# A change to a kernel

A Trainium2 kernel in raw Bass. Each change is traced through the code before it is run; then its result is given, and at the end why.

## The inputs

From the reference program:

~~~python
kernel_name = 'mk_hybrid_d1_jaxref_r8_850f54'
~~~

The reference program's inputs, by name, type and shape:

~~~text
L0_attn_a_x: float32 [2, 1024, 128]
L0_attn_a_norm_w: float32 [128]
L0_attn_a_in_w: float32 [512, 128]
L0_attn_a_in_b: float32 [512]
L0_attn_a_dwa_k: float32 [256, 1, 4]
L0_attn_a_dwa_b: float32 [256]
L0_attn_a_A: float32 [256, 16]
L0_attn_a_Bm: float32 [16, 256]
L0_attn_a_sym_k: float32 [256, 1, 9]
L0_attn_a_sym_b: float32 [256]
L0_attn_a_pw_w: float32 [256, 256]
L0_attn_a_pw_b: float32 [256]
L0_attn_a_ha_w: float32 [128, 256]
L0_attn_a_ha_b: float32 [128]
L0_attn_a_hb_w: float32 [128, 256]
L0_attn_a_hb_b: float32 [128]
L0_attn_a_fuse_w: float32 [256, 256]
L0_attn_a_fuse_b: float32 [256]
L0_attn_a_out_w: float32 [128, 256]
L0_attn_a_out_b: float32 [128]
L0_attn_b_qkv_w: float32 [384, 128]
L0_attn_b_qkv_b: float32 [384]
L0_attn_b_out_w: float32 [128, 128]
L0_attn_b_out_b: float32 [128]
L0_ffn_fast_b: float32 [16, 16]
L0_ffn_w_fc: float32 [512, 128]
L0_ffn_w_proj: float32 [128, 512]
L0_ffn_u: float32 [512, 16]
L0_ffn_v: float32 [16, 128]
L0_ffn_gate: float32 []
~~~

## The kernel

This version passes the check below. Parts that the changes do not touch are left out, as marked.

~~~python
import itertools
from contextlib import ExitStack
import concourse.bass as bass
from concourse import mybir
F32 = mybir.dt.float32
F32R = mybir.dt.float32r
ALU = mybir.AluOpType
ACT = mybir.ActivationFunctionType
AX = mybir.AxisListType
P = 128
B, L, D = 2, 1024, 128
NT = B * L // P
BT = L // P
CH = 512
NCH = B * L // CH
TC = CH // P
DI = 2 * D
KC = DI // P
DS = 16
DC = 4
KS = 9
PAD = 4
LP = L + 2 * PAD
HID = 512
KH = HID // P
RANK = 16
H, HD = 16, 8
QH = 4
GQ = H // QH
NQ = B * GQ
PARTS = 2
RJ = 2
HALF = 64
SHIFT_ROW = HALF - PARTS
NBUF = 3
NV = 2
VW = 32
VPAD = 16
VB = VPAD + VW
EPS_LN, EPS_RMS = 1e-5, 1e-6
SCALE = float(HD) ** -0.5
NI = 2 * NQ
NR = 3
NPB = 4
EBANKS = (0, 1, 3)
O_BANK = 2
MBANKS = ((4, 5), (6, 7))
HT = QH * TC
NU = NI * HT
LEAD = 8
TURN_MAX_AT = 2
TURN_O_AT = 2
COPY_O_AFTER = 2
HEADS = (2, 3, 0, 1)
LAST_HEAD = 1
LATE_HEADS = (2, 0, 3, 1)
LATE_EBANKS = (4, 5)
def has_units(hn, s):
    return HT * (hn + 1) + LEAD + 2 * s < NU
def heads(hn, s):
    return HEADS if has_units(hn, s) else LATE_HEADS
def plan():
    e, m = itertools.count(), itertools.count()
    exps, turned_max, units, turned_o = {}, {}, {}, {}
    for u in range(HT + LEAD):
        if u == HT + TURN_MAX_AT:
            turned_max[0] = next(e)
        units[u] = next(m)
    for hn in range(NI):
        for s in range(BT):
            u = HT * (hn + 1) + LEAD + 2 * s
            if u % HT == TURN_MAX_AT and hn + 1 < NI:
                turned_max[hn + 1] = next(e)
            if s == TURN_O_AT and hn % 2 == 0 and hn:
                turned_o[hn // 2 - 1] = next(m)
            for j in heads(hn, s):
                exps[hn, s, j] = next(e)
            if u < NU:
                units[u], units[u + 1] = next(m), next(m)
    turned_o[NQ - 1] = next(m)
    return exps, turned_max, units, turned_o
E_EXP, E_TURN_MAX, M_UNIT, M_TURN_O = plan()
E_LATE = E_EXP[NI - 2, (NU - HT * (NI - 1) - LEAD) // 2 + 1, LATE_HEADS[0]]
AMONG = 4
ON_ACT = ((2, 2), (2, 3))
PROJECT_AT = (2, 3)
SHIFT = 16 * PARTS * 2
LOADS = 16 * 2 * PARTS * 2
LATE_LOADS = 16 * PARTS * 2
STORED = 16 * 2 * PARTS
IN_B, SYM_B, DWA_B, PW_B, HA_B, HB_B, FU_B, NORM, BQ, BK, SYM_X = 0, 4, 6, 8, 10, 11, 12, 14, 15, 16, 17
QD = P // 4
NVEC = SYM_X + 4
ROW_B = 2 * P + KC * DS
TURN_MIX, TURN_F1, TURN_QKV, TURN_F2 = (NCH * i for i in range(4))
TOK_MIX, TOK_F1, TOK_V, TOK_AO, TOK_F2 = [0, 1, 2, 3], [4, 5, 8, 9], [6, 7, 10, 11], [12, 13, 14, 15], [16, 17, 18, 19]
VAR0 = (0, 2, 2 + NCH, 2 + 2 * NCH)
WIDE_IN = 0
IN_ORDER = [(0, 2), (0, 3), (1, 2), (1, 3), (0, 0), (0, 1), (1, 0), (1, 1)]
WIDE_Y = WIDE_IN + 4 * NCH
WIDE_F1 = WIDE_Y + KC * NCH
WBX_READY, CB_READY, WP_READY = 16, 19, 21
Y_BANKS = (2, 3, 4, 5, 6, 0, 1, 7)
CONV_BANKS = (0, 1, 6, 7)
WIDE_F2 = WIDE_F1 + KH * NCH
QK_BANKS = ((2, 3), (4, 5), (2, 3), (2, 3))
def e_bank(slot):
    if slot < E_LATE:
        return EBANKS[slot % len(EBANKS)]
    at = (slot - E_LATE) % (len(EBANKS) + len(LATE_EBANKS))
    return EBANKS[(E_LATE + at) % len(EBANKS)] if at < len(EBANKS) else LATE_EBANKS[at - len(EBANKS)]
def m_banks(slot):
    return MBANKS[slot % 2]
def turn_bank(i):
    return 0 if i == TURN_QKV + NCH - 1 else i % 2
def tok_bank(i):
    return 1 if i in (TOK_F1[3], TOK_V[2], TOK_V[3]) else 6 + i % 2
def build(nc, ins, out):
    x_d, norm_w, in_w, in_b, dwa_k, dwa_b, A_d, Bm_d, sym_k, sym_b, pw_w, pw_b, ha_w, ha_b, hb_w, hb_b, \
        fuse_w, fuse_b, out_w, out_b, qkv_w, qkv_b, ao_w, ao_b, fb_d, wfc_d, wproj_d, u_d, v_d, gate_d = ins
    ctx = ExitStack()
    with ctx:
        def sb(name, shape, dt=F32):
            return ctx.enter_context(nc.sbuf_tensor(name, shape, dt))
        def sem(name):
            return ctx.enter_context(nc.semaphore(name))
# ... lines 127 to 148 left out
        ident = sb("ident", [P, P])
# ... lines 150 to 153 left out
        ob_T = sb("ob_T", [P, ROW_B + NVEC])
# ... lines 155 to 180 left out
        hT = sb("hT", [P, B * L])
# ... lines 182 to 192 left out
        v_tok = us[:, :, :].rearrange("p b l -> p (b l)")[:, 0:NT * H * HD].rearrange("p (i d) -> p i d", i=NT)
# ... lines 194 to 206 left out
        qk_s = [attn_f[:, 0:2 * PARTS * CH], gate_f[:, NR * CH:(NR + 2 * PARTS) * CH]]
        qk_s = [b.rearrange("p (w i c) -> p w i c", w=2, i=PARTS) for b in qk_s]
# ... lines 209 to 217 left out
        ps = [ctx.enter_context(nc.psum_tensor(f"ps{i}", [P, 2 * CH], F32)) for i in range(4)]
        def bank(i):
            return ps[i // 2][:, i % 2 * CH:(i % 2 + 1) * CH]
        def pair(i):
            return ps[i // 2][:, :]
        q_scr = nc.dram_tensor("q_scr", [PARTS, B, 2, 2 * GQ * HD, RJ, CH], F32, kind="Internal").ap()
        k_scr = nc.dram_tensor("k_scr", [PARTS, B, 2 * GQ * HD, RJ, 2, CH], F32, kind="Internal").ap()
# ... lines 225 to 235 left out
        turn_mm, turned = sem("turn_mm"), sem("turned")
        wide_mm, wide_read = sem("wide_mm"), sem("wide_read")
        tok_mm, tok_read = sem("tok_mm"), sem("tok_read")
        u_mm, u_read, conv_done, silu_done = sem("u_mm"), sem("u_read"), sem("conv_done"), sem("silu_done")
        taps_mm, taps_silu = sem("taps_mm"), sem("taps_silu")
        sq_ready = sem("sq_ready")
        part0_ready = sem("part0_ready")
        qk_mm, qk_read, coef_ready = sem("qk_mm"), sem("qk_read"), sem("coef_ready")
# ... lines 244 to 249 left out
        m_mm, m_read, nm_ready, shift_split = sem("m_mm"), sem("m_read"), sem("nm_ready"), sem("shift_split")
# ... lines 251 to 262 left out
            def load_x(c):
                sp.dma_start(x[:, TC * c:TC * c + TC, :], x_src[:, TC * c:TC * c + TC, :]).then_inc(s_x[c], 16)
# ... lines 265 to 284 left out
            def store_parts(c):
                b, half = divmod(c, 2)
                for w, scr in ((0, q_scr[:, b, half, :, :, :]), (1, k_scr[:, b, :, :, half, :])):
                    sp.wait_ge(qk_read, 2 * c + w + 1)
                    for i in range(PARTS):
                        sp.dma_start(scr[i, :, :, :].rearrange("x j t -> (x j) t"),
                                     qk_s[c % 2][:, w, i, :]).then_inc(scr_done[c % 2], 16)
            def load_k(n):
                b, g = divmod(n, GQ)
                for a in range(2):
                    rows = slice((a * GQ + g) * HD, (a * GQ + g + 1) * HD)
                    for i in range(PARTS):
                        at = a * HALF + i * PARTS * HD
                        src = k_scr[:, b, rows, :, :, :].rearrange("i d j h t -> d i (j h t)")
                        dst = kt[n % NBUF][at:at + PARTS * HD, :, :, :].bitcast(F32)
                        sp.dma_start(dst.rearrange("x j h t -> x (j h t)"), src).then_inc(qk_in[n % NBUF], 16)
            def load_q(n, half):
                b, g = divmod(n, GQ)
                landed = (qk_in, q1_in)[half][n % NBUF]
                for a in range(2):
                    rows = slice((a * GQ + g) * HD, (a * GQ + g + 1) * HD)
                    for i in range(PARTS):
                        at = a * HALF + i * PARTS * HD
                        src = q_scr[i, b, half, rows, :, :].rearrange("d j t -> d (j t)")
                        dst = qt[n % NBUF][at:at + PARTS * HD, half, :, :].bitcast(F32)
                        sp.dma_start(dst.rearrange("x j t -> x (j t)"),
                                     src.unsqueeze(1).broadcast_to([HD, PARTS, RJ * CH])).then_inc(landed, 16)
            def load_quad(n):
                load_k(n)
                load_q(n, 0)
                load_q(n, 1)
            def load_shift(hn):
                sp.wait_ge(shift_split, hn + 1)
                n, half = divmod(hn, 2)
                for a in range(2):
                    for i in range(PARTS):
                        at = a * HALF + SHIFT_ROW + i
                        dst = qt[n % NBUF][at:at + 1, half, :, :].bitcast(F32)
                        sp.dma_start(dst.rearrange("a j (k p) -> a (j k) p", p=P),
                                     nm_s[a * HT // 2:(a + 1) * HT // 2, i, :]).then_inc(shift_in, 16)
# ... lines 325 to 400 left out
            def bias_rows(c):
                tiles = slice(TC * c, TC * (c + 1))
                pool.wait_ge(xn_ready, NCH * 2 + c + 1)
                pool.tensor_tensor(x[:, tiles, :], x[:, tiles, :],
                                   aob_bc[:, :].unsqueeze(1).broadcast_to([P, TC, D]), ALU.add).then_inc(ao_biased, 1)
            pool.wait_ge(tok_read, TOK_V[-1] + 1)
            def quad_v(n):
                b, g = divmod(n, GQ)
                if n >= NV:
                    pool.wait_ge(pv_mm, 2 * BT * (n - NV + 1))
                src = v_tok[:, b * BT:(b + 1) * BT, :].rearrange("p c (j g d) -> p g c j d", g=GQ, d=HD)
                pool.tensor_copy(v4[n % NV][:, :, :, VPAD:VPAD + HD], src[:, g, :, :, :]).then_inc(v4_ready, 1)
            def split_shift(hn):
                pool.wait_ge(nm_ready, hn + 1)
                pool.tensor_tensor(nm_s[:, 1, :], nm[:, :], nm_s[:, 0, :], ALU.subtract).then_inc(shift_split, 1)
# ... lines 416 to 427 left out
        def _(act):
# ... lines 429 to 434 left out
            act.dma_start(vec_n[SYM_X:SYM_X + 4, :].rearrange("r (c i) -> r c i", c=NCH), sym_x).then_inc(s_vec, 16)
            def root(f, lo, hi, k=0):
                act.activation(small[:, f, k + 1, lo:hi], small[:, f, k, lo:hi], ACT.Sqrt).then_inc(std_ready, 1)
            def turn_copy(i):
                c = i % NCH
                act.wait_ge(turn_mm, i + 1)
                act.activation(hT[:, c * CH:(c + 1) * CH], bank(turn_bank(i)), ACT.Copy).then_inc(turned, 1)
            def ev(k, dst, src, func=ACT.Copy, **kw):
                act.wait_ge(setup_mm, k)
                act.activation(dst, src, func, **kw).then_inc(setup_ev, 1)
            def flat(w):
                return w[:, :, :].rearrange("p m o -> p (m o)")
            def first_std(b):
                act.wait_ge(var_ready, b + 1)
                tiles = slice(BT * b, BT * (b + 1))
                act.activation(small[:, 0, 2:4, tiles], small[:, 0, 0:2, tiles], ACT.Sqrt).then_inc(std_ready, 1)
            def sent_in(b, at):
                q, m = IN_ORDER[at]
                i = WIDE_IN + b * len(IN_ORDER) + at
                act.wait_ge(wide_mm, i + 1)
                src, bias = bank(2 + i % 4), vcol[:, IN_B + m:IN_B + m + 1]
                if m < KC:
                    act.activation(gate[:, b, m, q * CH:(q + 1) * CH], src, ACT.Sigmoid,
                                   bias=bias).then_inc(wide_read, 1)
                else:
                    act.activation(val[:, b, m - KC, PAD + q * CH:PAD + (q + 1) * CH], src, ACT.Identity,
                                   bias=bias).then_inc(wide_read, 1)
            first_std(0)
            act.wait_ge(s_norm, 16)
# ... lines 464 to 479 left out
            def silu(b):
                act.wait_ge(conv_done, 2 * (b + 1))
                act.activation(acc[:, b, 0, :], acc[:, b, 0, :], ACT.Silu).then_inc(silu_done, 1)
# ... lines 483 to 511 left out
            for i in range(2):
                act.wait_ge(setup_mm, 14)
                act.activation(wbx_T[:, 2 * i:2 * i + 2, :].rearrange("p r o -> p (r o)"), bank(i),
                               ACT.Copy).then_inc(setup_ev, 1)
            silu(1)
            ev(15, v3[:, :], bank(7)[:, 0:1], ACT.Identity, bias=vcol[:, HA_B:HA_B + 1])
# ... lines 518 to 522 left out
            ev(18, fc_T[:, :], bank(3))
            def stds(f, c):
                act.wait_ge(var_ready, VAR0[f] + c + 1)
                root(f, TC * c, TC * (c + 1))
            def first_parts(c):
                for w in range(2):
                    act.wait_ge(qk_mm, 2 * c + w + 1)
                    if c >= 2:
                        act.wait_ge(scr_done[c % 2], STORED * (c // 2))
                    act.activation(qk_s[c % 2][:, w, 0, :].bitcast(F32R), bank(QK_BANKS[c][w]), ACT.Identity,
                                   bias=ob_T[:, ROW_B + BQ + w:ROW_B + BQ + w + 1]).then_inc(part0_ready, 1)
            def rectify(c, wide0, sq0):
                for m in range(KH):
                    i, n = wide0 + KH * c + m, KH * c + m
                    act.wait_ge(wide_mm, i + 1)
                    if sq0 + n >= NR:
                        act.wait_ge(sq_ready, sq0 + n - NR + 1)
                    act.activation(relu[:, n % NR, :], bank(2 + i % 4), ACT.Relu).then_inc(wide_read, 1)
            def rectify_square(c):
                for m in range(KH + 1):
                    if m < KH:
                        n = KH * c + m
                        act.wait_ge(wide_mm, WIDE_F1 + n + 1)
                        act.wait_ge(sq_ready, n - NR + 1)
                        act.activation(relu[:, n % NR, :], bank(2 + (WIDE_F1 + n) % 4), ACT.Relu).then_inc(wide_read, 1)
                    if m:
                        n = KH * c + m - 1
                        act.wait_ge(wide_read, WIDE_F1 + n + 1)
                        if m == 1:
                            act.wait_ge(sq_ready, KH * c)
                            act.wait_ge(tok_mm, TOK_F1[c - 2] + 1)
                        act.activation(r2_buf[:, c % 2, m - 1, :], relu[:, n % NR, :], ACT.Square).then_inc(sq_ready, 1)
            def normed(f, c, k):
                act.wait_ge(coef_ready, k)
                for i in range(TC * c, TC * (c + 1)):
                    ins = act.activation(h[:, i, :], x[:, i, :], ACT.Identity, scale=small[:, f, 2, i:i + 1],
                                         bias=small[:, f, 3, i:i + 1])
                ins.then_inc(xn_ready, 1)
            stds(1, 0)
            stds(1, 1)
            turn_copy(TURN_F1)
            stds(1, 2)
            turn_copy(TURN_F1 + 1)
            rectify(0, WIDE_F1, 0)
            stds(1, 3)
            rectify(1, WIDE_F1, 0)
            turn_copy(TURN_F1 + 2)
            turn_copy(TURN_F1 + 3)
            stds(2, 0)
            stds(2, 1)
            rectify_square(2)
            turn_copy(TURN_QKV)
            turn_copy(TURN_QKV + 1)
            first_parts(0)
            first_parts(1)
            rectify_square(3)
            stds(2, 2)
            normed(2, 2, 1)
            turn_copy(TURN_QKV + 2)
            stds(2, 3)
            normed(2, 3, 2)
            first_parts(2)
            turn_copy(TURN_QKV + 3)
            first_parts(3)
            def negate(hn):
                act.wait_ge(e_mm, E_TURN_MAX[hn] + 1)
                if hn:
                    act.wait_ge(shift_in, hn * SHIFT)
                src = bank(e_bank(E_TURN_MAX[hn]))[0:HT, 0:P]
                act.activation(nm[:, :], src, ACT.Copy, scale=-1.0)
                act.activation(nm_s[:, 0, :].bitcast(F32R), src, ACT.Copy, scale=-1.0).then_inc(e_read, 1)
                act.wait_ge(e_read, E_TURN_MAX[hn] + 1)
                act.sem_inc(nm_ready, 1)
            def copy_o(n):
                act.wait_ge(pv_mm, (n + 1) * 2 * BT)
                if n:
                    act.wait_ge(m_mm, M_TURN_O[n - 1] + 1)
                act.activation(o_sb[:, :], bank(O_BANK), ACT.Copy).then_inc(o_copied, 1)
            negate(0)
            for i in range(2):
# ... lines 603 to 630 left out
        def _(dve):
            steps = [0]
            def settled(ins):
                steps[0] += 1
                ins.then_inc(dve_step, 1)
                dve.wait_ge(dve_step, steps[0])
# ... lines 637 to 649 left out
            def chunk_stats(f, c):
                stats(f, TC * c, TC * (c + 1))
            def norm(f, c):
                lo, hi = TC * c, TC * (c + 1)
                dve.wait_ge(std_ready, VAR0[f] + c + 1)
                settled(dve.reciprocal(small[:, f, 2, lo:hi], small[:, f, 1, lo:hi]))
                settled(dve.scalar_tensor_tensor(out=small[:, f, 3, lo:hi], in0=mv[:, f, lo:hi, 0], scalar=-1.0,
                                                 in1=small[:, f, 2, lo:hi], op0=ALU.mult, op1=ALU.mult))
                if (f, c) in ON_ACT:
                    dve.sem_inc(coef_ready, 1)
                    return
                for i in range(lo, hi):
                    ins = dve.tensor_scalar(h[:, i, :], x[:, i, :], small[:, f, 2, i:i + 1],
                                            small[:, f, 3, i:i + 1], ALU.mult, ALU.add)
                    if i == hi - 1:
                        ins.then_inc(xn_ready, 1)
            def x_stats(c):
                dve.wait_ge(s_x[c], 16)
                for i in range(TC * c, TC * (c + 1)):
                    dve.bn_stats(st[:, 0, i, :], x[:, i, :]).then_inc(dve_step, 1)
                steps[0] += TC
            def x_vars(b):
                lo, hi = BT * b, BT * (b + 1)
                dve.wait_ge(dve_step, steps[0])
                for i in range(lo, hi):
                    dve.bn_aggr(mv[:, 0, i, :], st[:, 0, i, :]).then_inc(dve_step, 1)
                steps[0] += BT
                dve.wait_ge(dve_step, steps[0])
                settled(dve.tensor_scalar(small[:, 0, 0, lo:hi], mv[:, 0, lo:hi, 1], EPS_LN, None, ALU.add))
                dve.scalar_tensor_tensor(out=small[:, 0, 1, lo:hi], in0=small[:, 0, 0, lo:hi], scalar=EPS_RMS,
                                         in1=mv[:, 0, lo:hi, 1], op0=ALU.mult, op1=ALU.add).then_inc(var_ready, 1)
            def x_coefs(b):
                lo, hi = BT * b, BT * (b + 1)
                dve.wait_ge(std_ready, b + 1)
                settled(dve.reciprocal(small[:, 0, 4:6, lo:hi], small[:, 0, 2:4, lo:hi]))
                settled(dve.scalar_tensor_tensor(out=small[:, 0, 7, lo:hi], in0=mv[:, 0, lo:hi, 0], scalar=-1.0,
                                                 in1=small[:, 0, 5, lo:hi], op0=ALU.mult, op1=ALU.mult))
            def x_norm(c):
                for i in range(TC * c, TC * (c + 1)):
                    ins = dve.tensor_scalar(h[:, i, :], x[:, i, :], small[:, 0, 5, i:i + 1],
                                            small[:, 0, 7, i:i + 1], ALU.mult, ALU.add)
                ins.then_inc(xn_ready, 1)
# ... lines 692 to 737 left out
            def gated(m):
                for c in range(NCH):
                    b, q = divmod(c, 2)
                    dve.wait_ge(wide_mm, WIDE_Y + NCH * m + c + 1)
                    dve.scalar_tensor_tensor(out=gate[:, b, m, q * CH:(q + 1) * CH], in0=bank(Y_BANKS[NCH * m + c]),
                                             scalar=cb[:, m:m + 1], in1=gate[:, b, m, q * CH:(q + 1) * CH],
                                             op0=ALU.add, op1=ALU.mult).then_inc(wide_read, 1)
            def mixed(c):
                dve.wait_ge(tok_mm, TOK_MIX[c] + 1)
                dve.wait_ge(xr_ready, TC * (c + 1))
                add_tokens(TOK_MIX, c, xr)
            def add_tokens(tok, c, base):
                tiles = slice(TC * c, TC * (c + 1))
                dve.tensor_tensor(x[:, tiles, :].rearrange("p i d -> p (i d)"), bank(tok_bank(tok[c])),
                                  base[:, tiles, :].rearrange("p i d -> p (i d)"), ALU.add).then_inc(tok_read, 1)
            dve.wait_ge(setup_ev, 4)
            for b in range(B):
                dve.wait_ge(wide_read, WIDE_IN + 8 * b + 4)
                conv(b, [(0, 0, CH), (0, CH, CH)])
            dve.wait_ge(s_w_tern, 16 * 2)
# ... lines 758 to 778 left out
            dve.tensor_tensor(tern_fc[:, :, :].rearrange("p m d -> p (m d)"),
                              tern_fc[:, :, :].rearrange("p m d -> p (m d)"), tern_lo[:, :],
                              ALU.subtract).then_inc(tern_ready, 1)
            dve.tensor_tensor(tern_pr[:, :], tern_pr[:, :], tern_pl[:, :], ALU.subtract).then_inc(tern_ready, 1)
            dve.wait_ge(setup_ev, CB_READY)
            gated(0)
            gated(1)
            def squares(c, wide0, tok):
                for m in range(KH):
                    i = wide0 + KH * c + m
                    dve.wait_ge(wide_read, i + 1)
                    if c >= 2 and m == 0:
                        dve.wait_ge(tok_mm, tok[c - 2] + 1)
                    r = relu[:, (KH * c + m) % NR, :]
                    dve.tensor_tensor(r2_buf[:, c % 2, m, :], r, r, ALU.mult).then_inc(sq_ready, 1)
            def take_tokens(tok, c):
                dve.wait_ge(tok_mm, tok[c] + 1)
                add_tokens(tok, c, x)
            def qkv_out(c):
                tiles = slice(TC * c, TC * (c + 1))
                for w in range(2):
                    dve.wait_ge(part0_ready, 2 * c + w + 1)
                    dve.scalar_tensor_tensor(out=qk_s[c % 2][:, w, 1, :].bitcast(F32R), in0=bank(QK_BANKS[c][w]),
                                             scalar=ob_T[:, ROW_B + BQ + w:ROW_B + BQ + w + 1], in1=qk_s[c % 2][:, w, 0, :],
                                             op0=ALU.add, op1=ALU.subtract).then_inc(qk_read, 1)
                dve.wait_ge(tok_mm, TOK_V[c] + 1)
                dve.tensor_tensor(v_tok[:, tiles, :], bank(tok_bank(TOK_V[c])).rearrange("p (i d) -> p i d", d=D),
                                  bv_bc[:, :].unsqueeze(1).broadcast_to([P, TC, D]), ALU.add).then_inc(tok_read, 1)
            def mix_stats(c):
                dve.wait_ge(tok_read, TOK_MIX[c] + 1)
                chunk_stats(1, c)
            mixed(0)
# ... lines 811 to 814 left out
            mixed(2)
            norm(1, 1)
            mix_stats(2)
            mixed(3)
            norm(1, 2)
            mix_stats(3)
            def unit_max(u):
                item, x = divmod(u, HT)
                c, jj, a = x // 4, x // 2 % 2, x % 2
                lo, _ = m_banks(M_UNIT[u])
                if x == 0 and item >= 2:
                    dve.wait_ge(e_mm, E_TURN_MAX[item - 2] + 1)
                dve.wait_ge(m_mm, M_UNIT[u] + 1)
                at = (2 * a + jj) * TC + c
                dve.tensor_reduce(mx[:, item % 2, at:at + 1], pair(lo), AX.X, ALU.max).then_inc(m_read, 1)
            def norm_o(n):
                dve.wait_ge(m_mm, M_TURN_O[n] + 1)
                o = bank(m_banks(M_TURN_O[n])[0]).rearrange("p (c j f w) -> p c j f w", c=TC, j=QH, f=2)
                dve.reciprocal(o_rc[:, :, :, :], o[:, :, :, :, HD]).then_inc(rc_ready, 1)
                dve.wait_ge(rc_ready, n + 1)
                dst = attn[:, n, :, :].rearrange("p d (j c) -> p c j d", j=QH)
                for f in range(2):
                    ins = dve.tensor_tensor(dst[:, TC * f:TC * (f + 1), :, :], o[:, :, :, f, 0:HD],
                                            o_rc[:, :, :, f].unsqueeze(3).broadcast_to([P, TC, QH, HD]), ALU.mult)
                ins.then_inc(m_read, 1)
            def flatten(c, quads):
                b, q = divmod(c, 2)
                dst = h[:, TC * c:TC * (c + 1), :].rearrange("p d (j g w) -> p g d j w", j=QH, g=GQ)
                for g in quads:
                    src = attn[:, GQ * b + g, TC * q:TC * (q + 1), :].rearrange("p d (j w) -> p d j w", j=QH)
                    dve.tensor_copy(dst[:, g, :, :, :], src).then_inc(attn_flat, 1)
            def projected(c):
                dve.wait_ge(ao_biased, c + 1)
                take_tokens(TOK_AO, c)
                dve.wait_ge(tok_read, TOK_AO[c] + 1)
                chunk_stats(3, c)
            def take_normed(c):
                take_tokens(TOK_F1, c)
                dve.wait_ge(tok_read, TOK_F1[c] + 1)
                chunk_stats(2, c)
                norm(2, c)
            squares(0, WIDE_F1, TOK_F1)
            norm(1, 3)
            squares(1, WIDE_F1, TOK_F1)
            take_normed(0)
            take_normed(1)
            qkv_out(0)
            qkv_out(1)
            take_normed(2)
            unit_max(0)
            take_normed(3)
            unit_max(1)
            qkv_out(2)
            unit_max(2)
            unit_max(3)
            qkv_out(3)
            for u in range(AMONG, NU):
                n, at = divmod(u, 2 * HT)
                if at == 2 * HT - TURN_O_AT * 2 and n:
                    norm_o(n - 1)
                unit_max(u)
            dve.wait_ge(m_read, M_TURN_O[NQ - 2] + 1)
            for c, quads in ((0, range(GQ)), (1, range(GQ)), (2, range(GQ - 1)), (3, range(GQ - 1))):
                flatten(c, quads)
            projected(0)
            projected(1)
            norm_o(NQ - 1)
            dve.wait_ge(m_read, M_TURN_O[NQ - 1] + 1)
            flatten(2, [GQ - 1])
            flatten(3, [GQ - 1])
# ... lines 885 to 896 left out
        def _(pe):
# ... lines 898 to 913 left out
            def turn(i, src):
                if i >= 2:
                    pe.wait_ge(turned, i - 1)
                for t in range(TC):
                    mm = pe.transpose(bank(turn_bank(i))[:, t * P:(t + 1) * P], src(t), ident[:, :])
                mm.then_inc(turn_mm, 1)
            def turn_h(f, i):
                c = i % NCH
                pe.wait_ge(xn_ready, f * NCH + c + 1)
                turn(i, lambda t: h[:, TC * c + t, :])
            def wide(i, pairs):
                if i >= 4:
                    pe.wait_ge(wide_read, i - 3)
                for k, (w, a) in enumerate(pairs):
                    mm = pe.matmul(bank(2 + i % 4), w, a, start=(k == 0), stop=(k == len(pairs) - 1))
                mm.then_inc(wide_mm, 1)
            def tokens(i, pairs):
                if i >= 2:
                    pe.wait_ge(tok_read, i if tok_bank(i) == tok_bank(i - 1) else i - 1)
                for t in range(TC):
                    group = pairs(t)
                    for k, (a, w) in enumerate(group):
                        mm = pe.matmul(bank(tok_bank(i))[:, t * P:(t + 1) * P], a, w,
                                       start=(k == 0), stop=(k == len(group) - 1))
                mm.then_inc(tok_mm, 1)
            def sym_taps():
                for j in range(KS):
                    for r in range(4):
                        rows = slice(QD * r, QD * (r + 1))
                        for c in range(NCH):
                            b, q = divmod(c, 2)
                            mm = pe.matmul(bank(CONV_BANKS[r])[QD * c:QD * (c + 1), :], diag[rows, j, :],
                                           val[rows, b, KC - 1, q * CH + j:q * CH + j + CH],
                                           start=(j == 0), stop=(j == KS - 1), tile_position=(QD * r, QD * c))
                mm.then_inc(taps_mm, 1)
            def causal(k):
                for t in range(DC):
                    for c in range(NCH):
                        b, q = divmod(c, 2)
                        at = PAD - 1 + t + q * CH
                        mm = pe.matmul(bank(2)[QD * c:QD * (c + 1), :], ua[:, k, QD * t:QD * (t + 1)],
                                       val[:, b, k, at:at + CH], start=(k == 0 and t == 0),
                                       stop=(k == KC - 1 and t == DC - 1), tile_position=(0, QD * c))
                if k == KC - 1:
                    mm.then_inc(u_mm, 1)
# ... lines 959 to 1058 left out
            pe.wait_ge(tern_ready, 2)
            pe.wait_ge(wide_read, WIDE_Y + 1)
            for m in range(KH):
                mm = pe.transpose(bank(2)[:, m * P:(m + 1) * P], tern_pr[:, m * P:(m + 1) * P], ident[:, :])
            mm.then_inc(setup_mm, 1)
            pe.wait_ge(wide_read, WIDE_Y + 2)
            pe.matmul(bank(3), v_n[:, :], z_s[:, :], start=True, stop=False)
            for m in range(KH):
# ... lines 1067 to 1069 left out
            for c in range(NCH):
                b, q = divmod(c, 2)
                pe.wait_ge(wide_read, WIDE_Y + NCH + (NCH if c else 1))
                tokens(TOK_MIX[c],
                       lambda t: [(gate[:, b, k, q * CH + t * P:q * CH + (t + 1) * P], ob_T[:, k * P:(k + 1) * P])
                                  for k in range(KC)])
            turn_h(1, TURN_F1)
            def fc(c, turn0, wide0):
                pe.wait_ge(turned, turn0 + c + 1)
                for m in range(KH):
                    wide(wide0 + KH * c + m, [(fc_T[:, m * P:(m + 1) * P], hT[:, c * CH:(c + 1) * CH])])
            def proj(c, sq0, tok):
                pe.wait_ge(sq_ready, sq0 + KH * (c + 1))
                tokens(tok[c], lambda t: [(r2_buf[:, c % 2, m, t * P:(t + 1) * P], wp_T[:, m, :])
                                            for m in range(KH)])
            def qk(c):
                pe.wait_ge(turned, TURN_QKV + c + 1)
                pe.wait_ge(wide_read, WIDE_F1 + KH * (3 if c < 2 else 4))
                if c == 3:
                    pe.wait_ge(qk_read, 2 * c)
                for w in range(2):
                    pe.matmul(bank(QK_BANKS[c][w]), att_T[:, w, :], hT[:, c * CH:(c + 1) * CH],
                              start=True, stop=True).then_inc(qk_mm, 1)
            def v(c):
                tokens(TOK_V[c], lambda t: [(hT[:, c * CH + t * P:c * CH + (t + 1) * P], att_T[:, 2, :])])
            pe.wait_ge(setup_ev, WP_READY)
            def max_unit(u):
                slot = M_UNIT[u]
                if u % (2 * HT) == 0:
                    pe.wait_ge(qk_in[u // (2 * HT) % NBUF], loads(u // (2 * HT)))
                if u % (2 * HT) == HT:
                    pe.wait_ge(q1_in[u // (2 * HT) % NBUF], (u // (2 * HT) // NBUF + 1) * LATE_LOADS)
                if slot >= len(MBANKS):
                    pe.wait_ge(m_read, slot - 1)
            def max_mm(u, keys):
                (n, half), x = divmod(u // HT, 2), u % HT
                c, jj, a = x // 4, x // 2 % 2, x % 2
                rows, r = slice(a * HALF, a * HALF + SHIFT_ROW), n % NBUF
                mm = pe.matmul(bank(m_banks(M_UNIT[u])[keys]), qt[r][rows, half, jj, c * P:(c + 1) * P],
                               kt[r][rows, jj, keys, :], start=True, stop=True)
                if keys:
                    mm.then_inc(m_mm, 1)
            def unit(u):
                max_unit(u)
                max_mm(u, 0)
                max_mm(u, 1)
            def loads(n):
                return (n // NBUF + 1) * LOADS + 32
            fc(0, TURN_F1, WIDE_F1)
            turn_h(1, TURN_F1 + 1)
            fc(1, TURN_F1, WIDE_F1)
            turn_h(1, TURN_F1 + 2)
            turn_h(1, TURN_F1 + 3)
            proj(0, 0, TOK_F1)
            proj(1, 0, TOK_F1)
            fc(2, TURN_F1, WIDE_F1)
            turn_h(2, TURN_QKV)
            turn_h(2, TURN_QKV + 1)
            qk(0)
            qk(1)
            v(0)
            v(1)
            pe.wait_ge(qk_read, 4)
            fc(3, TURN_F1, WIDE_F1)
            proj(2, 0, TOK_F1)
            proj(3, 0, TOK_F1)
            turn_h(2, TURN_QKV + 2)
            pe.wait_ge(tok_read, TOK_F1[2] + 1)
            unit(0)
            unit(1)
            qk(2)
            v(2)
            unit(2)
            turn_h(2, TURN_QKV + 3)
            unit(3)
            qk(3)
            v(3)
            def e_free(slot):
                late, narrow = slot - E_LATE, len(EBANKS)
                if narrow <= late < narrow + len(LATE_EBANKS):
                    pe.wait_ge(m_read, M_UNIT[NU - 1] + 1)
                elif slot >= narrow:
                    pe.wait_ge(e_read, slot - (narrow if late < narrow else narrow + len(LATE_EBANKS)) + 1)
            def exp_mm(hn, s, j):
                (n, half), slot = divmod(hn, 2), E_EXP[hn, s, j]
                a, jj = divmod(j, 2)
                rows, r = slice(a * HALF, (a + 1) * HALF), n % NBUF
                e_free(slot)
                pe.matmul(bank(e_bank(slot)), kt[r][rows, jj, s // TC, s % TC * P:(s % TC + 1) * P],
                          qt[r][rows, half, jj, :], start=True, stop=True).then_inc(e_mm, 1)
            def turn_max(hn):
                slot = E_TURN_MAX[hn]
                pe.wait_ge(m_read, M_UNIT[HT * hn + HT - 1] + 1)
                e_free(slot)
                pe.transpose(bank(e_bank(slot))[0:HT, 0:P], mx[:, hn % 2, :], ident[:, :]).then_inc(e_mm, 1)
            def turn_o(n):
                slot = M_TURN_O[n]
                pe.wait_ge(o_copied, n + 1)
                pe.wait_ge(m_read, slot - 1)
                for t in range(TC):
                    mm = pe.transpose(bank(m_banks(slot)[0])[:, t * P:(t + 1) * P], o_sb[:, t * P:(t + 1) * P],
                                      ident[:, :])
                mm.then_inc(m_mm, 1)
# ... lines 1173 to 1189 left out
            def project(c):
                pe.wait_ge(attn_flat, (GQ, 2 * GQ, 4 * GQ - 1, 4 * GQ)[c])
                tokens(TOK_AO[c], lambda t: [(h[:, TC * c + t, :], att_T[:, 3, :])])
            for u in range(AMONG, HT + LEAD):
                if u == HT + TURN_MAX_AT:
                    pe.wait_ge(qk_read, 2 * NCH)
                    pe.wait_ge(tok_read, TOK_V[-1] + 1)
                    turn_max(0)
                unit(u)
            for hn in range(NI):
                n, half = divmod(hn, 2)
                pe.wait_ge(shift_in, (hn + 1) * SHIFT)
                for s in range(BT):
# ... lines 1203 to 1207 left out
                    if hn == NI - 1 and s in PROJECT_AT:
                        pe.wait_ge(m_read, M_UNIT[NU - 1] + 1)
                        project(PROJECT_AT.index(s))
                    if not has_units(hn, s):
# ... lines 1212 to 1237 left out
_INS = ['L0_attn_a_x', 'L0_attn_a_norm_w', 'L0_attn_a_in_w', 'L0_attn_a_in_b', 'L0_attn_a_dwa_k', 'L0_attn_a_dwa_b',
# ... lines 1239 to 1243 left out
def kernel(**inputs):
# ... lines 1245 to 1249 left out
    for name in _INS:
# ... lines 1251 to 1254 left out
        args.append(nc.dram_tensor(f"in_{name}", a.shape, mybir.dt.from_np(a.dtype), kind="ExternalInput").ap())
    out = nc.dram_tensor("out", (B, L, D), F32, kind="ExternalOutput").ap()
# ... lines 1257 to 1260 left out
~~~

## The check

Each version is built for the chip and then run in the instruction-level simulator with its race detector on. The run must end, and the outputs must be finite and agree with the reference within bounds. A version can fail by a data race, a semaphore race, a deadlock, NaN or inf, wrong values, a read of memory that it has not written, or a refusal by the build. The simulator fills memory that was never written with NaN and refuses most reads of bytes that still belong to an earlier tile.

## Change 1, to the kernel above

~~~diff
--- before.py
+++ after.py
@@ -81,7 +81,7 @@
     return exps, turned_max, units, turned_o
 E_EXP, E_TURN_MAX, M_UNIT, M_TURN_O = plan()
 E_LATE = E_EXP[NI - 2, (NU - HT * (NI - 1) - LEAD) // 2 + 1, LATE_HEADS[0]]
-AMONG = 4
+AMONG = 6
 ON_ACT = ((2, 2), (2, 3))
 PROJECT_AT = (2, 3)
 SHIFT = 16 * PARTS * 2
@@ -93,7 +93,7 @@
 NVEC = SYM_X + 4
 ROW_B = 2 * P + KC * DS
 TURN_MIX, TURN_F1, TURN_QKV, TURN_F2 = (NCH * i for i in range(4))
-TOK_MIX, TOK_F1, TOK_V, TOK_AO, TOK_F2 = [0, 1, 2, 3], [4, 5, 8, 9], [6, 7, 10, 11], [12, 13, 14, 15], [16, 17, 18, 19]
+TOK_MIX, TOK_F1, TOK_V, TOK_AO, TOK_F2 = [0, 1, 2, 3], [4, 5, 6, 7], [8, 9, 10, 11], [12, 13, 14, 15], [16, 17, 18, 19]
 VAR0 = (0, 2, 2 + NCH, 2 + 2 * NCH)
 WIDE_IN = 0
 IN_ORDER = [(0, 2), (0, 3), (1, 2), (1, 3), (0, 0), (0, 1), (1, 0), (1, 1)]
@@ -110,11 +110,7 @@
     at = (slot - E_LATE) % (len(EBANKS) + len(LATE_EBANKS))
     return EBANKS[(E_LATE + at) % len(EBANKS)] if at < len(EBANKS) else LATE_EBANKS[at - len(EBANKS)]
 def m_banks(slot):
-    return MBANKS[slot % 2]
-def turn_bank(i):
-    return 0 if i == TURN_QKV + NCH - 1 else i % 2
-def tok_bank(i):
-    return 1 if i in (TOK_F1[3], TOK_V[2], TOK_V[3]) else 6 + i % 2
+    return MBANKS[slot % 2 if slot >= AMONG else 0]
 def build(nc, ins, out):
     x_d, norm_w, in_w, in_b, dwa_k, dwa_b, A_d, Bm_d, sym_k, sym_b, pw_w, pw_b, ha_w, ha_b, hb_w, hb_b, \
         fuse_w, fuse_b, out_w, out_b, qkv_w, qkv_b, ao_w, ao_b, fb_d, wfc_d, wproj_d, u_d, v_d, gate_d = ins
@@ -438,7 +434,7 @@
             def turn_copy(i):
                 c = i % NCH
                 act.wait_ge(turn_mm, i + 1)
-                act.activation(hT[:, c * CH:(c + 1) * CH], bank(turn_bank(i)), ACT.Copy).then_inc(turned, 1)
+                act.activation(hT[:, c * CH:(c + 1) * CH], bank(i % 2), ACT.Copy).then_inc(turned, 1)
             def ev(k, dst, src, func=ACT.Copy, **kw):
                 act.wait_ge(setup_mm, k)
                 act.activation(dst, src, func, **kw).then_inc(setup_ev, 1)
@@ -531,8 +527,8 @@
                         act.wait_ge(scr_done[c % 2], STORED * (c // 2))
                     act.activation(qk_s[c % 2][:, w, 0, :].bitcast(F32R), bank(QK_BANKS[c][w]), ACT.Identity,
                                    bias=ob_T[:, ROW_B + BQ + w:ROW_B + BQ + w + 1]).then_inc(part0_ready, 1)
-            def rectify(c, wide0, sq0):
-                for m in range(KH):
+            def rectify(c, wide0, sq0, lo=0, hi=KH):
+                for m in range(lo, hi):
                     i, n = wide0 + KH * c + m, KH * c + m
                     act.wait_ge(wide_mm, i + 1)
                     if sq0 + n >= NR:
@@ -552,8 +548,8 @@
                             act.wait_ge(sq_ready, KH * c)
                             act.wait_ge(tok_mm, TOK_F1[c - 2] + 1)
                         act.activation(r2_buf[:, c % 2, m - 1, :], relu[:, n % NR, :], ACT.Square).then_inc(sq_ready, 1)
-            def normed(f, c, k):
-                act.wait_ge(coef_ready, k)
+            def normed(f, c):
+                act.wait_ge(coef_ready, ON_ACT.index((f, c)) + 1)
                 for i in range(TC * c, TC * (c + 1)):
                     ins = act.activation(h[:, i, :], x[:, i, :], ACT.Identity, scale=small[:, f, 2, i:i + 1],
                                          bias=small[:, f, 3, i:i + 1])
@@ -561,27 +557,31 @@
             stds(1, 0)
             stds(1, 1)
             turn_copy(TURN_F1)
+            rectify(0, WIDE_F1, 0, 0, 2)
             stds(1, 2)
             turn_copy(TURN_F1 + 1)
-            rectify(0, WIDE_F1, 0)
+            rectify(0, WIDE_F1, 0, 2, KH)
+            rectify(1, WIDE_F1, 0)
             stds(1, 3)
-            rectify(1, WIDE_F1, 0)
             turn_copy(TURN_F1 + 2)
+            stds(2, 0)
             turn_copy(TURN_F1 + 3)
-            stds(2, 0)
+            rectify(2, WIDE_F1, 0, 0, 1)
+            turn_copy(TURN_QKV)
+            rectify(2, WIDE_F1, 0, 1, 2)
             stds(2, 1)
-            rectify_square(2)
-            turn_copy(TURN_QKV)
+            first_parts(0)
+            rectify(2, WIDE_F1, 0, 2, 3)
             turn_copy(TURN_QKV + 1)
-            first_parts(0)
+            rectify(2, WIDE_F1, 0, 3, KH)
             first_parts(1)
             rectify_square(3)
             stds(2, 2)
-            normed(2, 2, 1)
+            normed(2, 2)
             turn_copy(TURN_QKV + 2)
             stds(2, 3)
-            normed(2, 3, 2)
             first_parts(2)
+            normed(2, 3)
             turn_copy(TURN_QKV + 3)
             first_parts(3)
             def negate(hn):
@@ -748,7 +748,7 @@
                 add_tokens(TOK_MIX, c, xr)
             def add_tokens(tok, c, base):
                 tiles = slice(TC * c, TC * (c + 1))
-                dve.tensor_tensor(x[:, tiles, :].rearrange("p i d -> p (i d)"), bank(tok_bank(tok[c])),
+                dve.tensor_tensor(x[:, tiles, :].rearrange("p i d -> p (i d)"), bank(6 + tok[c] % 2),
                                   base[:, tiles, :].rearrange("p i d -> p (i d)"), ALU.add).then_inc(tok_read, 1)
             dve.wait_ge(setup_ev, 4)
             for b in range(B):
@@ -783,8 +783,8 @@
             dve.wait_ge(setup_ev, CB_READY)
             gated(0)
             gated(1)
-            def squares(c, wide0, tok):
-                for m in range(KH):
+            def squares(c, wide0, tok, lo=0, hi=KH):
+                for m in range(lo, hi):
                     i = wide0 + KH * c + m
                     dve.wait_ge(wide_read, i + 1)
                     if c >= 2 and m == 0:
@@ -794,15 +794,15 @@
             def take_tokens(tok, c):
                 dve.wait_ge(tok_mm, tok[c] + 1)
                 add_tokens(tok, c, x)
-            def qkv_out(c):
+            def qk_out(c, w):
+                dve.wait_ge(part0_ready, 2 * c + w + 1)
+                dve.scalar_tensor_tensor(out=qk_s[c % 2][:, w, 1, :].bitcast(F32R), in0=bank(QK_BANKS[c][w]),
+                                         scalar=ob_T[:, ROW_B + BQ + w:ROW_B + BQ + w + 1], in1=qk_s[c % 2][:, w, 0, :],
+                                         op0=ALU.add, op1=ALU.subtract).then_inc(qk_read, 1)
+            def v_out(c):
                 tiles = slice(TC * c, TC * (c + 1))
-                for w in range(2):
-                    dve.wait_ge(part0_ready, 2 * c + w + 1)
-                    dve.scalar_tensor_tensor(out=qk_s[c % 2][:, w, 1, :].bitcast(F32R), in0=bank(QK_BANKS[c][w]),
-                                             scalar=ob_T[:, ROW_B + BQ + w:ROW_B + BQ + w + 1], in1=qk_s[c % 2][:, w, 0, :],
-                                             op0=ALU.add, op1=ALU.subtract).then_inc(qk_read, 1)
                 dve.wait_ge(tok_mm, TOK_V[c] + 1)
-                dve.tensor_tensor(v_tok[:, tiles, :], bank(tok_bank(TOK_V[c])).rearrange("p (i d) -> p i d", d=D),
+                dve.tensor_tensor(v_tok[:, tiles, :], bank(6 + TOK_V[c] % 2).rearrange("p (i d) -> p i d", d=D),
                                   bv_bc[:, :].unsqueeze(1).broadcast_to([P, TC, D]), ALU.add).then_inc(tok_read, 1)
             def mix_stats(c):
                 dve.wait_ge(tok_read, TOK_MIX[c] + 1)
@@ -815,9 +815,6 @@
             mixed(2)
             norm(1, 1)
             mix_stats(2)
-            mixed(3)
-            norm(1, 2)
-            mix_stats(3)
             def unit_max(u):
                 item, x = divmod(u, HT)
                 c, jj, a = x // 4, x // 2 % 2, x % 2
@@ -848,26 +845,47 @@
                 take_tokens(TOK_AO, c)
                 dve.wait_ge(tok_read, TOK_AO[c] + 1)
                 chunk_stats(3, c)
-            def take_normed(c):
+            def take_stats(c):
                 take_tokens(TOK_F1, c)
                 dve.wait_ge(tok_read, TOK_F1[c] + 1)
                 chunk_stats(2, c)
-                norm(2, c)
-            squares(0, WIDE_F1, TOK_F1)
+            squares(0, WIDE_F1, TOK_F1, 0, 2)
+            norm(1, 2)
+            squares(0, WIDE_F1, TOK_F1, 2, KH)
+            squares(1, WIDE_F1, TOK_F1)
+            mixed(3)
+            mix_stats(3)
+            take_stats(0)
             norm(1, 3)
-            squares(1, WIDE_F1, TOK_F1)
-            take_normed(0)
-            take_normed(1)
-            qkv_out(0)
-            qkv_out(1)
-            take_normed(2)
+            norm(2, 0)
+            take_stats(1)
+            squares(2, WIDE_F1, TOK_F1, 0, 1)
+            norm(2, 1)
+            qk_out(0, 0)
+            qk_out(0, 1)
+            squares(2, WIDE_F1, TOK_F1, 1, KH)
+            qk_out(1, 0)
+            qk_out(1, 1)
+            take_stats(2)
+            norm(2, 2)
+            take_tokens(TOK_F1, 3)
             unit_max(0)
-            take_normed(3)
+            dve.wait_ge(tok_read, TOK_F1[3] + 1)
+            chunk_stats(2, 3)
             unit_max(1)
-            qkv_out(2)
+            norm(2, 3)
+            qk_out(2, 0)
             unit_max(2)
+            qk_out(2, 1)
+            v_out(0)
             unit_max(3)
-            qkv_out(3)
+            v_out(1)
+            v_out(2)
+            unit_max(4)
+            qk_out(3, 0)
+            unit_max(5)
+            qk_out(3, 1)
+            v_out(3)
             for u in range(AMONG, NU):
                 n, at = divmod(u, 2 * HT)
                 if at == 2 * HT - TURN_O_AT * 2 and n:
@@ -915,7 +933,7 @@
                 if i >= 2:
                     pe.wait_ge(turned, i - 1)
                 for t in range(TC):
-                    mm = pe.transpose(bank(turn_bank(i))[:, t * P:(t + 1) * P], src(t), ident[:, :])
+                    mm = pe.transpose(bank(i % 2)[:, t * P:(t + 1) * P], src(t), ident[:, :])
                 mm.then_inc(turn_mm, 1)
             def turn_h(f, i):
                 c = i % NCH
@@ -929,11 +947,11 @@
                 mm.then_inc(wide_mm, 1)
             def tokens(i, pairs):
                 if i >= 2:
-                    pe.wait_ge(tok_read, i if tok_bank(i) == tok_bank(i - 1) else i - 1)
+                    pe.wait_ge(tok_read, i - 1)
                 for t in range(TC):
                     group = pairs(t)
                     for k, (a, w) in enumerate(group):
-                        mm = pe.matmul(bank(tok_bank(i))[:, t * P:(t + 1) * P], a, w,
+                        mm = pe.matmul(bank(6 + i % 2)[:, t * P:(t + 1) * P], a, w,
                                        start=(k == 0), stop=(k == len(group) - 1))
                 mm.then_inc(tok_mm, 1)
             def sym_taps():
@@ -1074,9 +1092,9 @@
                        lambda t: [(gate[:, b, k, q * CH + t * P:q * CH + (t + 1) * P], ob_T[:, k * P:(k + 1) * P])
                                   for k in range(KC)])
             turn_h(1, TURN_F1)
-            def fc(c, turn0, wide0):
+            def fc(c, turn0, wide0, lo=0, hi=KH):
                 pe.wait_ge(turned, turn0 + c + 1)
-                for m in range(KH):
+                for m in range(lo, hi):
                     wide(wide0 + KH * c + m, [(fc_T[:, m * P:(m + 1) * P], hT[:, c * CH:(c + 1) * CH])])
             def proj(c, sq0, tok):
                 pe.wait_ge(sq_ready, sq0 + KH * (c + 1))
@@ -1084,7 +1102,7 @@
                                             for m in range(KH)])
             def qk(c):
                 pe.wait_ge(turned, TURN_QKV + c + 1)
-                pe.wait_ge(wide_read, WIDE_F1 + KH * (3 if c < 2 else 4))
+                pe.wait_ge(wide_read, WIDE_F1 + KH * min(c + 2, NCH - 1) + (2, KH, 2, 2)[c] - (KH if c < 2 else 0))
                 if c == 3:
                     pe.wait_ge(qk_read, 2 * c)
                 for w in range(2):
@@ -1099,8 +1117,8 @@
                     pe.wait_ge(qk_in[u // (2 * HT) % NBUF], loads(u // (2 * HT)))
                 if u % (2 * HT) == HT:
                     pe.wait_ge(q1_in[u // (2 * HT) % NBUF], (u // (2 * HT) // NBUF + 1) * LATE_LOADS)
-                if slot >= len(MBANKS):
-                    pe.wait_ge(m_read, slot - 1)
+                if slot:
+                    pe.wait_ge(m_read, slot if slot <= AMONG else slot - 1)
             def max_mm(u, keys):
                 (n, half), x = divmod(u // HT, 2), u % HT
                 c, jj, a = x // 4, x // 2 % 2, x % 2
@@ -1109,41 +1127,6 @@
                                kt[r][rows, jj, keys, :], start=True, stop=True)
                 if keys:
                     mm.then_inc(m_mm, 1)
-            def unit(u):
-                max_unit(u)
-                max_mm(u, 0)
-                max_mm(u, 1)
-            def loads(n):
-                return (n // NBUF + 1) * LOADS + 32
-            fc(0, TURN_F1, WIDE_F1)
-            turn_h(1, TURN_F1 + 1)
-            fc(1, TURN_F1, WIDE_F1)
-            turn_h(1, TURN_F1 + 2)
-            turn_h(1, TURN_F1 + 3)
-            proj(0, 0, TOK_F1)
-            proj(1, 0, TOK_F1)
-            fc(2, TURN_F1, WIDE_F1)
-            turn_h(2, TURN_QKV)
-            turn_h(2, TURN_QKV + 1)
-            qk(0)
-            qk(1)
-            v(0)
-            v(1)
-            pe.wait_ge(qk_read, 4)
-            fc(3, TURN_F1, WIDE_F1)
-            proj(2, 0, TOK_F1)
-            proj(3, 0, TOK_F1)
-            turn_h(2, TURN_QKV + 2)
-            pe.wait_ge(tok_read, TOK_F1[2] + 1)
-            unit(0)
-            unit(1)
-            qk(2)
-            v(2)
-            unit(2)
-            turn_h(2, TURN_QKV + 3)
-            unit(3)
-            qk(3)
-            v(3)
             def e_free(slot):
                 late, narrow = slot - E_LATE, len(EBANKS)
                 if narrow <= late < narrow + len(LATE_EBANKS):
@@ -1190,10 +1173,54 @@
             def project(c):
                 pe.wait_ge(attn_flat, (GQ, 2 * GQ, 4 * GQ - 1, 4 * GQ)[c])
                 tokens(TOK_AO[c], lambda t: [(h[:, TC * c + t, :], att_T[:, 3, :])])
+            def unit(u):
+                max_unit(u)
+                max_mm(u, 0)
+                max_mm(u, 1)
+            def loads(n):
+                return (n // NBUF + 1) * LOADS + 32
+            fc(0, TURN_F1, WIDE_F1, 0, 2)
+            turn_h(1, TURN_F1 + 1)
+            fc(0, TURN_F1, WIDE_F1, 2, KH)
+            fc(1, TURN_F1, WIDE_F1)
+            proj(0, 0, TOK_F1)
+            turn_h(1, TURN_F1 + 2)
+            proj(1, 0, TOK_F1)
+            turn_h(1, TURN_F1 + 3)
+            fc(2, TURN_F1, WIDE_F1, 0, 1)
+            turn_h(2, TURN_QKV)
+            fc(2, TURN_F1, WIDE_F1, 1, 2)
+            qk(0)
+            fc(2, TURN_F1, WIDE_F1, 2, 3)
+            turn_h(2, TURN_QKV + 1)
+            fc(2, TURN_F1, WIDE_F1, 3, KH)
+            qk(1)
+            pe.wait_ge(qk_read, 2)
+            fc(3, TURN_F1, WIDE_F1, 0, 2)
+            pe.wait_ge(qk_read, 4)
+            fc(3, TURN_F1, WIDE_F1, 2, KH)
+            proj(2, 0, TOK_F1)
+            proj(3, 0, TOK_F1)
+            pe.wait_ge(wide_read, WIDE_F1 + KH * NCH)
+            unit(0)
+            v(0)
+            turn_h(2, TURN_QKV + 2)
+            unit(1)
+            qk(2)
+            unit(2)
+            v(1)
+            unit(3)
+            turn_h(2, TURN_QKV + 3)
+            v(2)
+            unit(4)
+            qk(3)
+            unit(5)
+            v(3)
+            pe.wait_ge(turned, TURN_QKV + NCH)
+            pe.wait_ge(qk_read, 2 * NCH)
+            pe.wait_ge(tok_read, TOK_V[-1] + 1)
             for u in range(AMONG, HT + LEAD):
                 if u == HT + TURN_MAX_AT:
-                    pe.wait_ge(qk_read, 2 * NCH)
-                    pe.wait_ge(tok_read, TOK_V[-1] + 1)
                     turn_max(0)
                 unit(u)
             for hn in range(NI):
~~~

### Trace

1. The hunks in order.
 - `AMONG` goes from 4 to 6. `TOK_F1` becomes 4..7 and `TOK_V` 8..11.
 - `m_banks` puts slots 0..5 on (4, 5). `turn_bank` and `tok_bank` go: turns use banks 0/1, tokens use 6/7.
 - `rectify`, `squares` and `fc` take `lo, hi`. `normed` takes its `coef_ready` count from `ON_ACT`.
 - ACT order: wide group 2 becomes four single `rectify` calls interleaved with `turn_copy` and `first_parts(0)`. `first_parts(2)` comes before `normed(2, 3)`.
 - DVE: `qkv_out` is split into `qk_out` and `v_out`; `mixed(3)`, norms, squares and unit_max(0..5) are reordered.
 - PE: `turn` and `tokens` use the plain banks, with `tokens` waiting for `tok_read >= i - 1`.
 - `qk` gets a new `wide_read` count. `max_unit` waits for `slot` up to slot 6.
 - The PE front sequence is rewritten, and the waits before `turn_max(0)` move ahead of the loop.

2. Constants. `WIDE_Y` = 16, `WIDE_F1` = 16 + 2*4 = 24. Wide i sits in `bank(2 + i % 4)`, so 24, 28, 32, 36 are bank 2; 33 and 37 bank 3; 34 and 38 bank 4; 35 and 39 bank 5. `TURN_F1` = 4, `TURN_QKV` = 8. `VAR0` = (0, 2, 6, 10).

3. Do the token banks hold? Chunk i waits for `tok_read >= i - 1`, which means token i-2 is read; that token is the previous user of bank 6 + i%2. The DVE reads in order mix 0..3, F1 0..3, V 0..3: `mixed(3)` precedes `take_stats(0)`, and `take_tokens(TOK_F1, 3)` precedes `v_out(0)`. The order matches 3, 4, ..., 11. This closes.

4. Do the M banks hold? Slots 0..5 share (4, 5). Slot 1 waits for `m_read >= 1`, slot 5 for 5, slot 6 (also (4, 5)) for 6. Slot 7 is (6, 7) and waits for 6; its banks are free because PE has waited for `tok_read >= TOK_V[-1] + 1` = 12. Slot 8 waits for 7, so slot 6 is read. Unit 0 needs banks 4 and 5 free: `pe.wait_ge(wide_read, WIDE_F1 + KH * NCH)` = 40 covers wide 38 and 39. This closes.

5. Can the first part deadlock? PE: wide 24, 25, then turn 5 (xn_ready 6, from `norm(1, 1)`, issued before the DVE squares). ACT: rectify 24, 25, `stds(1, 2)`, fed by `mix_stats(2)` ahead of `squares(0, ..., 0, 2)`; then `turn_copy(5)`. DVE `norm(1, 2)` waits for std_ready 5, given by `stds(1, 2)`. rectify of n = 7 waits for sq_ready 5, given by squares of group 1. `proj(0)` needs tok_read 3 and `proj(1)` tok_read 4 from `mixed(3)`, which stands behind squares(1) only. `stds(1, 3)`, `stds(2, 0)` and turns 6 and 7 follow their producers. No cycle in this part.

6. Middle part. PE: wide 32 (bank 2), turn 8 (xn_ready 9 from `norm(2, 0)`, which waits for std_ready 7), wide 33 (bank 3), `qk(0)`, wide 34, turn 9, wide 35, `qk(1)`. ACT: rectify 32, `turn_copy(8)`, rectify 33, `stds(2, 1)`, `first_parts(0)`, rectify 34, `turn_copy(9)`, rectify 35 (n = 11, sq_ready 9, given by DVE's `squares(2, ..., 0, 1)`), `first_parts(1)`. DVE `norm(2, 1)` waits for std_ready 8 from `stds(2, 1)`. Each wait has its producer earlier. No cycle.

7. What does `qk` wait for? The line is `WIDE_F1 + KH * min(c + 2, NCH - 1) + (2, KH, 2, 2)[c] - (KH if c < 2 else 0)`.
 - c = 0: 24 + 8 + 2 - 4 = 30.
 - c = 1: 24 + 12 + 4 - 4 = 36.
 - c = 2 and c = 3: 24 + 12 + 2 = 38.
 For c = 1 banks 4 and 5 were last wide 34 and 35; 36 means wide 35 is read. For c = 2 banks 2 and 3 were last wide 36 and 37; 38 is right. For c = 3 `qk_read >= 6` covers `qk(2)` too.

8. For c = 0, `QK_BANKS[0]` = (2, 3), last written by wide 32 and 33. Wide 33 being read means `wide_read` = 34, but the wait is for 30. Is the rest supplied elsewhere? `wide(33)` itself waits only for `i - 3` = 30, so the wait in `qk(0)` adds nothing. The other wait is `pe.wait_ge(turned, TURN_QKV + c + 1)` = 9, signalled by `turn_copy(TURN_QKV)`. On ACT, `rectify(2, WIDE_F1, 0, 0, 1)` comes before that copy, so the bank 2 read is ahead of it in ACT's FIFO. `rectify(2, WIDE_F1, 0, 1, 2)`, the read of bank 3, comes after it. Nothing PE waits for between wide 33 and `qk(0)` follows that read.

9. How do they meet? Wide 33's matmul increments `wide_mm` to 34 and ACT starts Relu from bank 3. PE meanwhile issues `qk(0)` w = 0 into bank 2 and then w = 1 with `start=True` into bank 3, over all partitions and 512 columns. ACT's read and PE's write of bank 3 are unordered. The Trainium skill's PSUM page says the chip does not arbitrate two engines on one bank and quadrant: it raises an error, and reads return wrong data. Should PE win, relu 33 would also hold projection values.

10. Remaining order. fc(3) wide 36, 37 stand behind `qk_read >= 2` and wide 38, 39 behind `qk_read >= 4`, so banks 2..5 are free of `qk(0)` and `qk(1)`. `rectify_square(3)`: n = 12 waits for sq_ready 10; the first Square waits for 12, all of which are DVE's, so its increments do not mix with DVE's. n = 15 waits for 13, met by the first Square.

11. Tail: unit(0), v(0) (tok_read 7), turn 10 (xn_ready 11 from `normed(2, 2)`), unit(1) (m_read 1), qk(2), unit(2), v(1) (tok_read 8), unit(3) (m_read 3), turn 11 (xn_ready 12; `norm(2, 3)` on DVE follows `unit_max(1)`), v(2) (tok_read 9 from `v_out(0)`, before `unit_max(3)`), unit(4), qk(3) (qk_read 6), unit(5), v(3) (tok_read 10). The DVE sequence supplies these in that order. `first_parts(2)` before `normed(2, 3)` needs only qk(2), which does not need turn 11. No deadlock.

12. Weighing. No cycle, no illegal operand and no semaphore mix were found. The certain fault is the count 30 in `qk(0)` where 34 is needed: PE's w = 1 matmul into bank 3 is ordered by nothing against ACT's Relu read of wide 33. It arises on every schedule as missing order, and comes before any output comparison. The forecast is a data race on PSUM bank 3.

Verdict before the run: it fails with a data race (chance of passing: 3 in 100).

### Result

The version failed with a data race.

~~~text
PsumBankConflict: PSUM bank conflict (core 0): Activation READ(ps1) and the earlier PE WRITE(ps1) both use PSUM bank 3, partitions 0-31, and nothing orders them: the earlier instruction is PE instruction #410 and engine Activation is only synchronized with PE instructions through #408.
Prior Instruction I-3690 :  PE Matmult out=[dt.float32@ps1_set+512:[[1024, 128], [1, 512]]] in=[dt.float32@hT_set:[[2048, 128], [1, 512]], dt.float32@att_T_set+128:[[512, 128], [1, 128]]] start_tensor_calc=True stop_tensor_calc=True tile_size=(128, 128) tile_position=(0, 0)  update:S[qk_mm]++1
Current Instruction I-610 : ACT Activation wait:S[sq_ready]>=7 out=[dt.float32@gate_set:[[4096, 128], [1, 512]]] in=[dt.float32@ps1_set+512:[[1024, 128], [1, 512]], 0, 1, 0] func=ActivationFunctionType.Relu  update:S[wide_read]++1
~~~

## Trying a fix

Steps 7 to 9 found this fault. PE instruction #410 is the `qk(0)` matmul for w = 1; the Activation waiting for `sq_ready` >= 7 is the Relu with n = 9, wide 33. Bank 3 needs `wide_read` 34; the subtraction of `KH` at c = 0 made it 30.

~~~diff
--- before.py
+++ after.py
@@ -1103,5 +1103,5 @@
             def qk(c):
                 pe.wait_ge(turned, TURN_QKV + c + 1)
-                pe.wait_ge(wide_read, WIDE_F1 + KH * min(c + 2, NCH - 1) + (2, KH, 2, 2)[c] - (KH if c < 2 else 0))
+                pe.wait_ge(wide_read, WIDE_F1 + KH * min(c + 2, NCH - 1) + (2, KH, 2, 2)[c] - (KH if c == 1 else 0))
                 if c == 3:
                     pe.wait_ge(qk_read, 2 * c)
~~~

The four counts become 34, 36, 38 and 38, so each `qk` follows the last wide read of its banks. The new wait cannot close a cycle: the Relu of wide 33 needs only `sq_ready` 7, supplied by `squares(1, WIDE_F1, TOK_F1)`, and stands before `first_parts(0)` on ACT. The printed front sequence otherwise orders its banks and buffers. The remaining risk is aliasing in left-out lines, since `mixed(3)` now follows two groups of squares. Chance of passing: 88 in 100.

The patched version passed the check.

The run confirms the count 34 and that no second fault shows in the simulator; the patched version was not run on a chip. The patch cures the fault: only c = 0 changes, and no part of the change is given up. The w = 0 matmul, for which 33 would do, shares the wait. The forecast's "needs only `sq_ready` 7" is false: that Relu also waits for `wide_mm` 34, given before `qk(0)`.

## Why change 1 failed

The deciding rule is that PE and ACT must not be in one PSUM bank and quadrant at the same time. It comes from the Trainium skill's PSUM page, which reports a hardware error and wrong read data when a TensorE write and a ScalarE read overlap. A chip would be harmed whenever they meet (not run). Before the change, `qk(0)` waited for `wide_read` 36, past every read of wide group 2.

The trace in hindsight. The trace's forecast was right, by the right cause. Step 8 decided it, and step 9 named the pair. Recounting gives 30, 36, 38, 38 as in step 7. Three remarks are false. Step 11 says `first_parts(2)` "needs only qk(2)"; it also waits for `scr_done[0]` to reach `STORED`, the stores of chunk 0, and the patched version shows that this wait is met. Step 11 also says that the DVE supplies the tail's counts "in that order"; `take_tokens(TOK_F1, 3)` gives `tok_read` 8 before `unit_max(0)` gives `m_read` 1, and ACT's `normed` calls give the `xn_ready` counts of turns 10 and 11. No wait of the tail loses its producer by this. Step 5 says "stands behind squares(1) only"; `mixed(3)` also stands behind both `squares(0, ...)` calls and `norm(1, 2)`. Its finding of no cycle survives, since those producers come earlier. The patched version keeps every other changed order, which settles the deadlock and semaphore doubts of steps 3 to 6, 10 and 11 for the simulator. No deciding step rested on left-out lines.

To carry over. When a group of bank writes is split and other work is put between its parts, recompute each bank-reuse wait so that it covers the read of the bank's last prior user, which is that user's index plus one on a semaphore that counts the reads from zero. A lower count is safe only where another awaited signal, such as the increment of a compute instruction issued after that read in the reader's queue, already orders it.
